# A change to a kernel

A Trainium2 kernel in raw Bass. Each change is traced through the code before it is run; then its result is given, and at the end why.

## The inputs

From the reference program:

~~~python
kernel_name = 'mk_xattn_ffn_d1_seqx_r4_38bf6c'
~~~

The reference program's inputs, by name, type and shape:

~~~text
x: float32 [4, 1024, 256]
ctx_1024: float32 [4, 154, 256]
L0_xattn_Wq: float32 [256, 256]
L0_xattn_Wk: float32 [256, 256]
L0_xattn_Wv: float32 [256, 256]
L0_xattn_Wp: float32 [256, 256]
L0_xattn_bp: float32 [256]
L0_xattn_ln_g: float32 [16]
L0_xattn_ln_b: float32 [16]
L0_ffn_W_gate_router: float32 [256, 8]
L0_ffn_expert_bias: float32 [8]
L0_ffn_Wg: float32 [8, 256, 192]
L0_ffn_Wu: float32 [8, 256, 192]
L0_ffn_Wd: float32 [8, 192, 256]
L0_ffn_Wg_s: float32 [256, 192]
L0_ffn_Wu_s: float32 [256, 192]
L0_ffn_Wd_s: float32 [192, 256]
~~~

## The kernel

This version passes the check below. Parts that the changes do not touch are left out, as marked.

~~~python
from contextlib import ExitStack
import concourse.bass as bass
from concourse import mybir
from concourse.bass import ds
import numpy as np
F32 = mybir.dt.float32
F16 = mybir.dt.float16
I32 = mybir.dt.int32
ALU = mybir.AluOpType
ACT = mybir.ActivationFunctionType
AX = mybir.AxisListType.X
P = 128
B, N, D = 4, 1024, 256
# ... lines 14 to 16 left out
G = H // GH
GW = GH * HD
KT = B + 1
R_ = M - P
CH = GH + 1
TT = 2
QH = 512
NB = B * N // QH
UNITS = NB * G
PIECES = B * N // (TT * P)
EARLY = 3
LATE = PIECES - 2
TILES = B * N // P
E, F = 8, 192
# ... lines 31 to 36 stand in the diff
GUARD = 64.0
NOWHERE = B * N
SPARE = (SLOTS - 2 * TILES) * P
QUADS = TILES // 4
PARTS = 4
PT = TILES // PARTS
PP = PIECES // PARTS
REGION = B * N + P
NOROW = E * REGION
ROWS = NOROW + SPARE
BIG = 1e30
BASE = 16
def quads(eng, tiles, body):
    body(0)
# ... lines 51 to 56 stand in the diff
          gate_c, x2_cols, sorted_rows, out):
    ctx = ExitStack()
    with ctx:
        def sb(name, shape, dt=F32):
            return ctx.enter_context(nc.sbuf_tensor(name, shape, dt))
        def ps(name, shape, dt=F32):
            return ctx.enter_context(nc.psum_tensor(name, shape, dt))
        def sem(name):
            return ctx.enter_context(nc.semaphore(name))
        def views(memory, *shapes):
            at, out_ = 0, []
            for shape in shapes:
                n_ = int(np.prod(shape))
                v_ = memory[:, at:at + n_]
                if len(shape) == 2:
                    v_ = v_.rearrange("p (a b) -> p a b", a=shape[0])
                if len(shape) == 3:
                    v_ = v_.rearrange("p (a b c) -> p a b c", a=shape[0], b=shape[1])
                out_.append(v_)
                at += n_
            return out_
# ... lines 78 to 88 left out
        X1 = sb("X1", [P, TILES, D])
        XR = sb("XR", [P, TILES, ROW])
        LGT = sb("LGT", [P, PP // 2, P])
        X2T = sb("X2T", [P, 2, TT * D])
        experts = sb("experts", [P, KC * E * 2 * F + FC * E * D])
        attn = sb("attn", [P, 2 * CH * QH + 3 * G * QH // 2])
        scores_in = sb("scores_in", [P, 2 * G * KT * P // 2 + 2 * B * G * P // 2])
        VS = sb("VS", [P, B, H, 2 * HD])
        VR = sb("VR", [P, B, G, GW])
        ON = sb("ON", [P, 2, 2 * HD])
        OR_ = sb("OR", [P, GH, HD])
        bias = sb("bias", [P, KT, H])
        biasR = sb("biasR", [P, B, G])
        guard = sb("guard", [P, 4])
        x_in = sb("x_in", [P, 2, KC, TT * P])
        OTT = sb("OTT", [P, 3, QH])
        rec = sb("rec", [P, 2, QH])
# ... lines 106 to 112 stand in the diff
        nq = sb("nq", [P, TT, G, GH, HD])
        qs = sb("qs", [P, TT, G, GH, 2, HD], F16)
        ostat = sb("ostat", [P, TT, 6])
        omv = sb("omv", [P, TT, 2])
        oln = sb("oln", [P, TT])
        orr = sb("orr", [P, TT])
        late_mv = sb("late_mv", [P, PIECES - LATE, TT, 2])
        late_r = sb("late_r", [P, PIECES - LATE, TT])
        pmem = attn[:, 0:2 * CH * QH]
        Pb = pmem.rearrange("p (a c n) -> p a c n", a=2, c=CH)
        qT = attn[:, 2 * CH * QH:].bitcast(F16).rearrange("p (a g n) -> p a g n", a=3, g=G)
        k_words = 2 * G * KT * P // 2
        KT_ = scores_in[:, 0:k_words].bitcast(F16).rearrange("p (l g n) -> p l g n", l=2, g=G)
        KR = scores_in[:, k_words:].bitcast(F16).rearrange("p (l g b n) -> p l g b n", l=2, g=G, b=B)
        scr = experts[:, :]
        khat_f, ktmp_f, kbias_f, khl_f, cen, wq_raw, wkv_sb, kss, kln, kr, gco = views(
            scr, (KT * D,), (KT * D,), (KT * D,), (2 * KT * D,), (KC, D), (KC, D), (KC, 2 * D), (KT * H,), (KT * H,), (KT * H,), (4, HD))
        khat, ktmp, kbias = (a.rearrange("p (r d) -> p r d", d=HD) for a in (khat_f, ktmp_f, kbias_f))
        khl = khl_f.bitcast(F16).rearrange("p (l t h a d) -> p l t h a d", l=2, t=KT, h=H, a=2)
# ... lines 132 to 142 stand in the diff
        gate = gate.bitcast(I32)
        spare_at = spare_at.bitcast(I32)
        xs_col, hs0, hs1, gs0, gs1 = views(scores_in[:, :], (2, 4, D), (2, 4, P), (2, 2, P), (4, P), (4, P))
        x_col, act_g, h_in, h_col = views(scores_in[:, :], (4, D), (4, F), (2, F), (4, D))
        x_row, y_out = views(VS[:, :, :, :].rearrange("p b h d -> p (b h d)"), (4, ROW), (4, D)) if False else (
            views(VS[:, :, :, :].rearrange("p b h d -> p (b h d)"), (4, ROW))[0], VR[:, :, :, :].rearrange("p b g d -> p (b g) d").rearrange(
                "p (k q) d -> p k (q d)", k=4))
        bankS = ps("bankS", [P, GH, 512])
        bankV = ps("bankV", [P, 512])
        bankD = ps("bankD", [P, 512])
        bankQ = ps("bankQ", [P, 512])
# ... lines 154 to 222 left out
        r_based = sem("r_based")
        spares = sem("spares")
        aside_n = {e_.engine: sem(f"aside{n_}") for n_, e_ in enumerate((nc.sync, nc.scalar, nc.vector, nc.gpsimd))}
# ... lines 226 to 244 left out
        f_ld = {k: [sem(f"{k}_ld{i}") for i in range(2)] for k in kinds_}
        f_xt, f_xc, f_gu, f_si, f_h, f_ht, f_hc, f_y, f_yd = (
            {k: sem(f"{k}_{n_}") for k in kinds_} for n_ in ("xt", "xc", "gu", "si", "h", "ht", "hc", "y", "yd"))
        e_dst = sem("e_dst")
        e_chain = sem("e_chain")
        y_st = [sem(f"y_st{i}") for i in range(4)]
# ... lines 251 to 256 left out
        def row_bank(h):
            return (bankV[:, :], bankD[:, :])[h]
# ... lines 259 to 273 left out
        def _(sp):
# ... lines 275 to 289 left out
            for b, (t0, t1) in enumerate(((EARLY * TT, 16), (16, TILES))):
                sp.dma_start(X1[:, t0:t1, :], x_t[:, t0:t1]).then_inc(x_rows[b + 1], 16)
            for dst, src in ((tri, tri_c[0]), (ones, tri_c[1]), (ebias, e_bias.partition_broadcast(P)), (rev, rev_c), (region, reg_c), (carry, reg_c),
                             (tokens, tok_c)):
# ... lines 294 to 322 left out
            def spare_rows(e):
                at = sp.value_load(spare_at[0:1, e:e + 1], min_val=0, max_val=NOROW - P)
                sp.dma_start(sorted_rows.rearrange("s p r -> (s p) r")[ds(at, P), :], fill_c[0]).then_inc(spare_in, 16)
# ... lines 326 to 333 left out
            for dst, src in ((tstart, tst_c), (gates_at, gate_c)):
# ... lines 335 to 346 left out
            for e in range(E):
                spare_rows(e)
            for a in range(QUADS - 3, QUADS):
                set_out(a)
            sp.wait_ge(spare_in, 16 * E)
            for i in range(4):
                sp.wait_ge(scat[i], 16 * (2 * TILES // 4))
            sp.wait_ge(routed, 1)
            sp.wait_ge(nowhere_set, 16)
            def load_rows(a):
                for h in range(2):
                    if not isinstance(a, int) or a >= 1:
                        sp.wait_ge(f_xt["e"], 2 * a + (h - 1))
                        sp.wait_ge(e_dst, 2 * a + (h - 1))
                    aside(sp)
                    for k in (2 * h, 2 * h + 1):
                        at = sp.value_load(rowt[0:1, ds(4 * a + k, 1)], min_val=0, max_val=ROWS // P - 1)
# ... lines 364 to 370 stand in the diff
                pool.dma_start(early_x[n], xT.rearrange("(k p) t -> p k t", p=P)[:, :, 256 * n:256 * (n + 1)]).then_inc(x_early[n], 16)
            def load(n):
                pool.wait_ge(u_ready, 1 if n == EARLY + 1 else n - 1)
                pool.dma_start(x_in[:, n % 2, :, :], xT.rearrange("(k p) t -> p k t", p=P)[:, :, 256 * n:256 * (n + 1)]).then_inc(x_ld[n % 2], 16)
            for a_ in range(2):
                for c in range(2):
                    pool.memset(ON[:, a_, c * HD:(c + 1) * HD], float(a_ == c))
            pool.memset(KR[:, :, :, :, :], 0.0)
            pool.memset(VS[:, :, :, :], 0.0).then_inc(v_zero, 1)
            load(EARLY + 1)
            load(EARLY)
            pool.wait_ge(k_norm, 1)
            pool.wait_ge(k_co, 1)
            pool.tensor_tensor(kbias, khat, gco[:, 1, :].unsqueeze(1).to_broadcast([P, KT * H, HD]), ALU.mult).then_inc(k_bp, 1)
            pool.wait_ge(k_fin, 1)
            keys_h = ktmp.rearrange("p (t h) d -> p t h d", t=KT)
            for a_ in range(2):
                pool.wait_ge(k_hl, a_ + 1)
                last = pool.tensor_tensor(khl[:, 1, :, :, a_, :], keys_h, khl[:, 0, :, :, a_, :], ALU.subtract)
# ... lines 390 to 392 left out
            for j in range(GH):
                for b in range(B):
                    if j + b > 0:
                        pool.wait_ge(b_rem, B * j + b)
                    pool.tensor_copy(biasR[32 * j:32 * j + 32, b, :].unsqueeze(2),
# ... lines 398 to 410 left out
            def biased(m):
                pool.wait_ge(qv_ready, m + 1)
                pool.tensor_tensor(X1[:, TT * m:TT * m + TT], X1[:, TT * m:TT * m + TT],
                                   bp_sb[:, :].unsqueeze(1).to_broadcast([P, TT, D]), ALU.add).then_inc(bias_done, 1)
# ... lines 415 to 418 left out
            for i in range(4):
                at = SPARE // 4 * i
                pool.dma_start(out[B * N + at:B * N + at + SPARE // 4].rearrange("(a p) d -> a p d", p=P), fill_c[2 * i:2 * i + 2, :, 0:D]).then_inc(y_st[i], 16)
# ... lines 422 to 429 left out
            def scattered(c, j):
                t, k = PT * c + j // 2, j % 2
                scatter(XR[:, t, :], pos[:, k, t:t + 1])
# ... lines 433 to 445 left out
            for j in range(2 * PT):
# ... lines 447 to 450 left out
            for j in range(2 * PT):
                if j % 4 == 0:
                    landed()
                scattered(2, j)
            pool.wait_ge(placed, 4)
            pool.wait_ge(x2_ready, LATE)
            pool.wait_ge(l_x2, len(late))
            for j in range(2 * PT):
                if j % 4 == 0:
                    landed()
                scattered(3, j)
            pool.wait_ge(out_set, 16 * QUADS)
# ... lines 463 to 469 stand in the diff
                for k in range(min(i, 2)):
                    landed = pool.value_load(gate[0:1, k, i:i + 1], min_val=BASE, max_val=BASE + 4 * SLOTS)
                    pool.wait_ge(y_st[(i - 1 - k) % 4], landed)
                    aside(pool)
                pool.indirect_dma_start(out, bass.IndirectOffsetOnAxis(ap=dest[:, i:i + 1], axis=0), y_out[:, i % 4], None,
                                        bounds_check=B * N + SPARE - 1, oob_is_err=True, compute_op=ALU.add).then_inc(y_st[i % 4], 16)
        @block.scalar
        def _(act):
            act.preload_act_table_set("natural_log_exp_and_others")
            def square(n):
# ... lines 480 to 490 left out
            def high(n):
# ... lines 492 to 494 left out
                act.activation(qs[:, :, :, :, 0, :].rearrange("p t g j d -> p (t g j) d"),
                               nq[:, :, :, :, :].rearrange("p t g j d -> p (t g j) d"), ACT.Copy).then_inc(q_hi, 1)
            def columns_out(n):
                act.wait_ge(qt_ready, n + 1)
                act.activation(qT[:, (n // 2) % 3, :, 256 * (n % 2):256 * (n % 2) + 256],
                               q_bank(n).bitcast(F16).rearrange("p (g t) -> p g t", g=G), ACT.Copy).then_inc(q_done, 1)
            def turned(i):
                hl, g = halves[i]
                act.wait_ge(kt_rd, i + 1)
                act.activation(KT_[:, hl, g, :], turn_bank[i % 3].bitcast(F16)[:, 0:KT * P], ACT.Copy).then_inc(kt_act, 1)
            def value_rows(b2):
# ... lines 506 to 509 left out
                for a_ in range(2):
                    act.activation(dst[:, :, :, a_, a_ * HD:(a_ + 1) * HD], src[:, :, :, a_, :], ACT.Copy).then_inc(v_rows, 1)
# ... lines 512 to 525 left out
            for a_ in range(2):
                act.activation(khl[:, 0, :, :, a_, :], keys_h, ACT.Copy).then_inc(k_hl, 1)
# ... lines 528 to 568 left out
            def out_columns(m):
# ... lines 570 to 572 left out
                act.activation(X2T[:, m % 2, :], bankR[:, :], ACT.Copy).then_inc(x2t_sb, 1)
            def logit_exps(c):
# ... lines 575 to 577 left out
                rows = (bankR if c < PARTS - 1 else bankD)[:, 0:PT * 32].rearrange("p (t e) -> p t e", e=32)
                act.activation(ex, rows[:, :, 0:E], ACT.Exp, scale=-1.0).then_inc(r_exp, 1)
# ... lines 580 to 620 left out
                shared_first(a)
                shared_second(a)
            out_root(LATE - 1)
            denominators(UNITS - 2)
            shared_first(0)
            out_columns(LATE - 1)
            act.preload_act_table_set("natural_log_exp_and_others")
            for k, m in enumerate(late):
                act.wait_ge(l_ov, k + 1)
                act.activation(late_r[:, k], late_mv[:, k, :, 1], ACT.Ln).then_inc(l_ln, 1)
                act.wait_ge(l_ln, k + 1)
                act.activation(late_r[:, k], late_r[:, k], ACT.Exp, scale=-0.5).then_inc(l_or, 1)
            def columns(a):
                for h in range(2):
                    act.wait_ge(f_xt["e"], 2 * a + (h + 1))
                    act.activation(x_col[:, 2 * h:2 * h + 2], row_bank(h).rearrange("p (t c) -> p t c", t=2), ACT.Copy) \
# ... lines 637 to 643 stand in the diff
                        act.activation(act_g[:, k], gate_bank(k)[:, 0:F], ACT.Silu).then_inc(f_si[kind], 1)
                    if more(a, tiles):
                        columns(a + 1)
                return gates
            for k, m in enumerate(late):
                act.wait_ge(l_xt, k + 1)
                act.wait_ge(x2t_st[k], 16 * (LATE // 2))
                act.activation(X2T[:, k, :], late_bank[k], ACT.Copy).then_inc(l_xs, 1)
            shared_second(0)
            shared(1)
            logit_exps(PARTS - 1)
            for a in range(2, QUADS):
                shared(a)
            columns(0)
            quads(act, SLOTS, ffn("e", SLOTS))
        @block.tensor
        def _(pe):
            def times_two(bank, width, columns, weights):
                for t in range(TT):
                    for k in range(KC):
                        last = pe.matmul(bank[:, t * width:(t + 1) * width], columns(t, k), weights[:, k, :], start=(k == 0), stop=(k == KC - 1))
# ... lines 665 to 670 left out
            def values(b2):
                if b2 >= 3:
                    pe.wait_ge(v_rows, 2)
                for b in range(2):
                    for k in range(KC):
                        at = (2 * b2 + b + (1 if b2 >= 2 else 0)) * P
                        last = pe.matmul(value_bank[b2 % 3][:, b * D:(b + 1) * D], c_x[:, k, at:at + P],
# ... lines 678 to 765 left out
            def weighted(u):
# ... lines 767 to 771 left out
                at = [(GW * (u % 2) + 32 * c, GW * (1 - u % 2) + 32 * c) for c in range(2)]
                ones_r = OR_[:, :, :].rearrange("p j d -> p (j d)")
                for a_ in range(2):
                    for c, (v_at, d_at) in enumerate(at):
                        pe.matmul(bankV[v_at:v_at + 32, :], VS[:, b, GH * g + 2 * c + a_, :], Pb[:, u % 2, 2 * c + a_, :], start=(a_ == 0), stop=False)
                    for c, (v_at, d_at) in enumerate(at):
                        pe.matmul(bankD[d_at:d_at + 32, :], ON[:, a_, :], Pb[:, u % 2, 2 * c + a_, :], start=(a_ == 0), stop=False)
                for c, (v_at, d_at) in enumerate(at):
                    pe.matmul(bankV[v_at:v_at + 32, :], VR[:, b, g, 32 * c:32 * c + 32], Pb[:, u % 2, GH, :], start=False, stop=True)
                for c, (v_at, d_at) in enumerate(at):
# ... lines 782 to 800 left out
            def counts(c, bank):
# ... lines 802 to 804 left out
                pe.matmul(bank[:, TT * E:TT * E + E], tri, total, start=True, stop=True)
                pe.matmul(bank[:, TT * E + E:TT * E + 2 * E], ones, total, start=True, stop=True).then_inc(r_sum, 1)
# ... lines 807 to 816 left out
            for n in range(NB):
                for g in range(G):
# ... lines 819 to 831 left out
                    else:
                        m = 2 * n - 2 + g // 2
                        if m >= 0:
# ... lines 835 to 837 left out
                            else:
# ... lines 839 to 841 left out
                                if c >= 1 and step == 2:
                                    pe.wait_ge(r_based, c)
# ... lines 844 to 858 left out
            def shared_down(a):
# ... lines 860 to 863 left out
                half = P // 2
                for t in range(2):
                    for r, bank in enumerate(banks):
                        pe.matmul(bank[:, t * D:(t + 1) * D], hs0[:, a % 2, 2 * r + t], wds_sb[:, 0, :], start=True, stop=False)
                    for r, bank in enumerate(banks):
                        rows = slice(half * r, half * r + half)
# ... lines 870 to 882 left out
                pe.wait_ge(l_x2, k + 1)
                turn_two(late_bank[k], XR[:, TT * m:TT * m + TT]).then_inc(l_xt, 1)
            shared_up(1, 1)
            pe.wait_ge(l_xs, 2)
            logits(late_bank[0]).then_inc(l_lg, 1)
            shared_down(0)
            shared_up(1, 2)
            pe.wait_ge(l_done, 1)
            logit_rows(late_bank[1])
            pe.wait_ge(o_done, LATE // 2)
            counts(2, bankR)
            def expert(tile):
                return pe.value_load(etile[0:1, ds(tile, 1)], min_val=0, max_val=E - 1)
            def transposes(a, h):
                pe.wait_ge(f_ld["e"][h], 32 * a + 32)
                for t in range(2):
                    for k in range(KC):
                        last = pe.transpose(row_bank(h)[:, (t * KC + k) * P:(t * KC + k + 1) * P], x_row[:, 2 * h + t, k * P:(k + 1) * P], id32[:, :])
                last.then_inc(f_xt["e"], 1)
            def ffn(kind, tiles):
                def four(a):
                    def up(k, e_):
                        if k % 2 == 0:
                            pe.wait_ge(f_xc["e"], 2 * a + (k // 2 + 1))
                        for c in range(KC):
                            rhs = wgu_sb[:, c, ds(e_, 1), :].rearrange("p o f -> p (o f)")
                            last = pe.matmul(gate_bank(k)[:, 0:2 * F], x_col[:, k, c * P:(c + 1) * P], rhs, start=(c == 0), stop=(c == KC - 1))
                        last.then_inc(f_gu[kind], 1)
                    def turn(k):
                        pe.wait_ge(f_h[kind], 4 * a + (k + 1))
                        for c in range(FC):
                            last = pe.transpose((bankQ, bankR)[k % 2][0:FP, c * P:(c + 1) * P], h_in[:, k % 2, c * FP:(c + 1) * FP], id32[:, :])
                        last.then_inc(f_ht[kind], 1)
                    def down(k, e_):
                        pe.wait_ge(f_hc[kind], 4 * a + (k + 1))
                        if k >= 2 or not isinstance(a, int) or a >= 1:
                            pe.wait_ge(f_yd[kind], 4 * a + (k - 1))
                        for c in range(FC):
                            rhs = wd_sb[0:FP, c, ds(e_, 1), :].rearrange("p o d -> p (o d)")
# ... lines 922 to 931 stand in the diff
                        if k >= 2:
# ... lines 933 to 943 stand in the diff
                shared_up(a, 1)
                if a == PARTS - 1:
                    counts(PARTS - 1, late_bank[0])
                shared_down(a - 1)
                shared_up(a, 2)
            for a in range(2, QUADS):
                shared(a)
            shared_down(QUADS - 1)
            pe.wait_ge(w_in, 16 * (KC + FC))
            pe.wait_ge(routed, 1)
            transposes(0, 0)
            transposes(0, 1)
            quads(pe, SLOTS, ffn("e", SLOTS))
        @block.vector
        def _(dve):
            link_n = [0]
            def link(ins):
                link_n[0] += 1
                ins.then_inc(pre, 1)
                dve.wait_ge(pre, link_n[0])
            each = lambda a, r: a.unsqueeze(1).to_broadcast([P, r, HD])
            dve.wait_ge(kv_in, 16 * 2)
            v = wkv_sb[:, :, 0:D].rearrange("p k (h d) -> p k h d", d=HD)
            link(dve.tensor_reduce(hmean[:, :, 0, :], v, AX, ALU.add))
            link(dve.tensor_scalar(hmean[:, :, 0, :], hmean[:, :, 0, :], 1.0 / HD, None, ALU.mult))
            for k in range(KC):
                last = dve.tensor_tensor(v[:, k], v[:, k], hmean[:, k, 0, :].unsqueeze(2).to_broadcast([P, H, HD]), ALU.subtract)
# ... lines 971 to 973 left out
            link(dve.tensor_reduce(hmean[:, :, 1, :], v, AX, ALU.add))
            link(dve.tensor_scalar(hmean[:, :, 1, :], hmean[:, :, 1, :], 1.0 / HD, None, ALU.mult))
            for k in range(KC):
                last = dve.tensor_tensor(wq_sb[:, k, :].rearrange("p (h d) -> p h d", d=HD), v[:, k],
                                         hmean[:, k, 1, :].unsqueeze(2).to_broadcast([P, H, HD]), ALU.subtract)
            last.then_inc(w_h, 1)
            dve.wait_ge(g_in, 16 * 4)
            link(dve.tensor_scalar(gco[:, 0:2, :], gb[:, :, :], SCALE, None, ALU.mult))
            link(dve.tensor_tensor(gco[:, 1, :], gco[:, 1, :], gb[:, 0, :], ALU.mult))
            dve.tensor_tensor(gco[:, 0, :], gco[:, 0, :], gb[:, 0, :], ALU.mult)
            link(dve.tensor_tensor(gco[:, 2, :], gb[:, 1, :], gb[:, 1, :], ALU.mult))
            link(dve.tensor_reduce(gco[:, 3, 0:1], gco[:, 2, :], AX, ALU.add))
            dve.tensor_scalar(gco[:, 3, 1:2], gco[:, 3, 0:1], SCALE, None, ALU.mult).then_inc(k_co, 1)
            dve.tensor_copy(OR_[:, :, :], own_sb[:, :].unsqueeze(2).to_broadcast([P, GH, HD]))
            def stats(t0, tiles):
                for t in range(tiles):
                    last = dve.bn_stats(xstat[:, t, :], X1[:, t0 + t, :])
                link(last)
                for t in range(tiles):
                    last = dve.bn_aggr(xmv[:, t, :], xstat[:, t, :])
                link(last)
                link(dve.tensor_scalar(qeps[:, 0:tiles], xmv[:, 0:tiles, 1], EPS, EPS, ALU.add, ALU.mult))
            def spreads(n, at):
# ... lines 997 to 999 left out
                link(dve.tensor_reduce(qss[:, n % 2], squares(n).rearrange("p (h d) -> p h d", d=HD), AX, ALU.add))
                for t in range(TT):
                    last = dve.tensor_scalar(qss[:, n % 2, t * H:(t + 1) * H], qss[:, n % 2, t * H:(t + 1) * H], 1.0 / HD,
                                             qeps[:, at + t:at + t + 1], ALU.mult, ALU.add)
                last.then_inc(qv_ready, 1)
            def queries(n):
# ... lines 1006 to 1009 left out
                dve.tensor_tensor(nq_h, q_bank(n).rearrange("p (h d) -> p h d", d=HD),
                                  qr[:, n % 2].unsqueeze(2).to_broadcast([P, TT * H, HD]), ALU.mult).then_inc(nq_ready, 1)
                hi, lo = (qs[:, :, :, :, l, :].rearrange("p t g j d -> p (t g j) d") for l in range(2))
                dve.wait_ge(q_hi, n + 1)
                dve.tensor_tensor(lo, nq_h, hi, ALU.subtract).then_inc(qs_ready, 1)
# ... lines 1015 to 1018 left out
            def value_rest(b2):
                dve.wait_ge(v_rd, b2 + 3)
                for b in range(2):
                    dve.tensor_tensor(VR[:, 2 * b2 + b].rearrange("p g (j d) -> p g j d", d=HD),
                                      value_bank[(b2 + 2) % 3][:, b * D:(b + 1) * D].rearrange("p (g j d) -> p g j d", g=G, d=HD),
                                      own_sb[:, :].unsqueeze(1).unsqueeze(3).to_broadcast([P, G, GH, HD]), ALU.mult).then_inc(v_rest, 1)
            dve.wait_ge(k_sq, 1)
            link(dve.tensor_reduce(kss, ktmp, AX, ALU.add))
            dve.tensor_scalar(kss, kss, 1.0 / HD, EPS, ALU.mult, ALU.add).then_inc(k_ss, 1)
# ... lines 1028 to 1030 left out
            dve.tensor_tensor(khat, key_bank.rearrange("p (r d) -> p r d", d=HD), kr.unsqueeze(2).to_broadcast([P, KT * H, HD]), ALU.mult) \
# ... lines 1032 to 1034 left out
            link(dve.tensor_tensor(ktmp, khat, each(gco[:, 0, :], KT * H), ALU.mult))
# ... lines 1036 to 1040 left out
            link(dve.tensor_reduce(bias_f, kbias, AX, ALU.add))
# ... lines 1042 to 1049 left out
            link(dve.tensor_reduce(kss, khat, AX, ALU.add))
            dve.tensor_scalar(kss, kss, float(HD), 1e-30, ALU.mult, ALU.add).then_inc(gu_in, 1)
# ... lines 1052 to 1057 left out
            dve.tensor_reduce(guard[:, 0:1], kr, AX, ALU.max).then_inc(k_u, 1)
            queries(2)
            dve.wait_ge(u_all, 1)
            link(dve.tensor_scalar(guard[:, 2:3], guard[:, 1:2], -1.0, GUARD, ALU.mult, ALU.add))
# ... lines 1062 to 1068 left out
            def norm(u):
# ... lines 1070 to 1074 left out
                link(dve.tensor_tensor(rec[:, 1], bankD[:, :], rec[:, 0], ALU.mult))
                link(dve.scalar_tensor_tensor(out=rec[:, 1], in0=rec[:, 1], scalar=-2.0, in1=rec[:, 0], op0=ALU.add, op1=ALU.mult))
                for at in (0, GW):
                    dve.scalar_tensor_tensor(out=OTT[at:at + GW, (u // 2) % 3, :], in0=bankV[at:at + GW, :], scalar=-1.0,
                                             in1=rec[GW - at:2 * GW - at, 1], op0=ALU.mult, op1=ALU.mult).then_inc(pv_norm, 1)
# ... lines 1080 to 1091 left out
            def out_rows(m):
# ... lines 1093 to 1095 left out
                for t in range(TT):
                    last = dve.tensor_scalar(XR[:, TT * m + t, 0:D], X1[:, TT * m + t], omv[:, t, 0:1], orr[:, t:t + 1], ALU.subtract, ALU.mult)
# ... lines 1098 to 1101 left out
            tile_of = lambda a: a.unsqueeze(2).to_broadcast([P, PT, E])
            of_e = lambda a: a.unsqueeze(1).to_broadcast([P, PT, E])
            def scored(c):
# ... lines 1105 to 1107 left out
                link(dve.tensor_scalar(ex, ex, 1.0, None, ALU.add))
                link(dve.reciprocal(sc, ex))
                link(dve.tensor_tensor(sbias, sc, of_e(ebias), ALU.add))
            def best(k):
                link(dve.tensor_reduce(small[:, 1], sbias, AX, ALU.max))
                link(dve.tensor_tensor(cand, sbias, tile_of(small[:, 1]), ALU.is_equal))
                link(dve.tensor_tensor(cand, cand, of_e(rev), ALU.mult))
                link(dve.tensor_reduce(small[:, 2 + k], cand, AX, ALU.max))
            def taken(k):
                oh = (oh1, oh2)[k]
                link(dve.tensor_tensor(oh, cand, tile_of(small[:, 2 + k]), ALU.is_equal))
                link(dve.tensor_tensor(cand, oh, sc, ALU.mult))
                link(dve.tensor_reduce(small[:, 4 + k], cand, AX, ALU.add))
                if k == 0:
                    link(dve.scalar_tensor_tensor(out=sbias, in0=oh, scalar=-BIG, in1=sbias, op0=ALU.mult, op1=ALU.add))
            def counted(c):
                link(dve.tensor_tensor(cum_a, oh1, oh2, ALU.add))
                a_, b_ = cum_a, cum_b
                for step_ in (1, 2, 4):
                    dve.tensor_copy(b_[:, 0:step_], a_[:, 0:step_])
                    link(dve.tensor_tensor(b_[:, step_:], a_[:, step_:], a_[:, 0:PT - step_], ALU.add))
                    a_, b_ = b_, a_
                if c >= 1:
                    dve.wait_ge(r_sum, c)
                dve.tensor_copy(total, a_[:, PT - 1, :]).then_inc(r_tot, 1)
            def weights():
                link(dve.tensor_tensor(slot, cum_b, oh1, ALU.subtract))
                link(dve.tensor_tensor(slot, slot, oh2, ALU.subtract))
                link(dve.tensor_tensor(small[:, 6], small[:, 4], small[:, 5], ALU.add))
                link(dve.tensor_scalar(small[:, 6], small[:, 6], 1e-20, None, ALU.add))
                link(dve.reciprocal(small[:, 7], small[:, 6]))
                link(dve.tensor_tensor(wts, small[:, 4:6], small[:, 7].unsqueeze(1).to_broadcast([P, 2, PT]), ALU.mult))
            def sums_of(c, bank):
# ... lines 1141 to 1146 stand in the diff
                for k, oh in enumerate((oh1, oh2)):
                    link(dve.tensor_tensor(cand, slot, oh, ALU.mult))
                    link(dve.tensor_reduce(pos_f[:, k], cand, AX, ALU.add))
                link(dve.tensor_copy(pos[:, :, PT * c:PT * c + PT], pos_f))
                link(dve.tensor_copy(XR[:, PT * c:PT * c + PT, D], tokens[:, PT * c:PT * c + PT]))
                link(dve.tensor_copy(XR[:, PT * c:PT * c + PT, D + 2:D + 4].rearrange("p t k -> p k t"), wts))
                dve.tensor_scalar(XR[:, PT * c:PT * c + PT, D + 1], small[:, 2], -1.0, float(E), ALU.mult, ALU.add).then_inc(placed, 1)
            for n in range(NB):
                for g in range(G):
                    u, pc = G * n + g, q_piece(n, g)
                    if g % 2 == 0:
# ... lines 1158 to 1202 left out
            def rows_of(k, m):
                dve.wait_ge(l_or, k + 1)
                for t in range(TT):
                    last = dve.tensor_scalar(XR[:, TT * m + t, 0:D], X1[:, TT * m + t], late_mv[:, k, t, 0:1], late_r[:, k, t:t + 1],
                                             ALU.subtract, ALU.mult)
                last.then_inc(l_x2, 1)
            def spare_rows():
                dve.wait_ge(t_in, 16 * 2)
                link(dve.tensor_tensor(count[:, 0], carry, region, ALU.subtract))
                n_i = count[:, 1].bitcast(I32)
                link(dve.tensor_scalar(n_i, count[:, 0], float(P - 1), None, ALU.add))
                link(dve.tensor_scalar(n_i, n_i, 7, 7, ALU.arith_shift_right, ALU.logical_shift_left))
                link(dve.tensor_copy(padded, n_i))
                dve.tensor_copy(spare_at, carry).then_inc(spares, 1)
            def tile_tables():
                a_, b_ = padded, sums[:, 0]
                for n_, step_ in enumerate((1, 2, 4)):
                    dve.tensor_copy(b_[:, 0:step_], a_[:, 0:step_])
                    link(dve.tensor_tensor(b_[:, step_:], a_[:, step_:], a_[:, 0:E - step_], ALU.add))
                    a_, b_ = b_, sums[:, 1 - n_ % 2]
# ... lines 1223 to 1234 stand in the diff
                link(dve.tensor_copy(rowt, behind))
                link(dve.tensor_scalar(etf, etf, float(E - 1), None, ALU.min))
                dve.tensor_copy(etile, etf).then_inc(routed, 1)
            def places(a):
                for h in range(2):
                    dve.wait_ge(f_ld["e"][h], 32 * a + 32)
                    aside(dve)
                    of_row = lambda c: x_row[:, 2 * h:2 * h + 2, D + c]
                    dve.tensor_copy(dest[:, ds(4 * a + 2 * h, 2)], of_row(0))
                    dve.tensor_tensor(sel[:, 0], of_row(1), etf[:, ds(4 * a + 2 * h, 2)], ALU.is_equal).then_inc(e_chain, 1)
                    dve.wait_ge(e_chain, 4 * a + (2 * h + 1))
                    dve.tensor_tensor(sel[:, 1], sel[:, 0], of_row(2), ALU.mult)
                    dve.scalar_tensor_tensor(out=sel[:, 2], in0=sel[:, 0], scalar=-1.0, in1=of_row(3), op0=ALU.add, op1=ALU.mult).then_inc(e_chain, 1)
                    dve.wait_ge(e_chain, 4 * a + (2 * h + 2))
                    aside(dve)
                    dve.tensor_tensor(w_slot[:, ds(4 * a + 2 * h, 2)], sel[:, 1], sel[:, 2], ALU.subtract).then_inc(e_dst, 1)
            def ffn(kind, tiles):
                def four(a):
                    def inner(k):
                        dve.wait_ge(f_si[kind], 4 * a + (k + 1))
                        if k >= 2 or not isinstance(a, int) or a >= 1:
                            dve.wait_ge(f_ht[kind], 4 * a + (k - 1))
                        dve.tensor_tensor(h_in[:, k % 2], act_g[:, k], gate_bank(k)[:, F:2 * F], ALU.mult).then_inc(f_h[kind], 1)
                    def columns(k):
                        dve.wait_ge(f_ht[kind], 4 * a + (k + 1))
                        aside(dve)
                        dve.tensor_copy(h_col[0:FP, k], (bankQ, bankR)[k % 2][0:FP, 0:D]).then_inc(f_hc[kind], 1)
                    def result(k):
                        dve.wait_ge(f_y[kind], 4 * a + (k + 1))
                        if not isinstance(a, int) or a >= 1:
                            dve.wait_ge(y_st[k], BASE + 16 * a)
                        dve.wait_ge(e_dst, 2 * a + (k // 2 + 1))
                        aside(dve)
                        w_k = w_slot[:, ds(4 * a + k, 1)]
                        dve.tensor_tensor(y_out[:, k], down_bank(k), w_k.to_broadcast([P, D]), ALU.mult).then_inc(f_yd[kind], 1)
                    inner(0)
                    inner(1)
                    columns(0)
# ... lines 1273 to 1286 stand in the diff
                for r, bank in enumerate((bankS[:, 3, :], bankQ[:, :])):
                    xt = X1[:, 4 * a + 2 * r:4 * a + 2 * r + 2]
                    dve.tensor_tensor(xt, xt, bank.rearrange("p (t d) -> p t d", t=2), ALU.add).then_inc(s_yd, 1)
            def shared_first(a):
                dve.wait_ge(s_gu, 3 * a + 2)
                dve.wait_ge(s_si, 2 * a + 1)
                if a >= 2:
                    dve.wait_ge(s_y, a - 1)
                dve.tensor_tensor(hs0[:, a % 2], gs0, bankS[:, 1, :].rearrange("p (t c) -> p t c", t=4), ALU.mult).then_inc(s_h, 1)
            def shared_second(a):
                half = P // 2
                dve.wait_ge(s_gu, 3 * a + 3)
                dve.wait_ge(s_si, 2 * a + 2)
                for r in range(2):
                    last = dve.tensor_tensor(hs1[half * r:half * r + half, a % 2], gs1[0:half, 2 * r:2 * r + 2],
                                             bankS[half:P, 2, 2 * P * r:2 * P * r + 2 * P].rearrange("p (t c) -> p t c", t=2), ALU.mult)
# ... lines 1303 to 1324 left out
            scored(PARTS - 1)
# ... lines 1326 to 1332 left out
            counted(PARTS - 1)
            weights()
            shared_first(3)
            sums_of(PARTS - 1, late_bank[0])
            places_of(PARTS - 1)
# ... lines 1338 to 1347 left out
            quads(dve, SLOTS, ffn("e", SLOTS))
_OUT = (B, N, D)
def kernel(**inputs):
# ... lines 1351 to 1364 left out
    a["wr"] = np.concatenate([g["L0_ffn_W_gate_router"], np.zeros((D, 32 - E), np.float32)], axis=1)
# ... lines 1366 to 1375 left out
    gate, up, down = g["L0_ffn_Wg_s"], g["L0_ffn_Wu_s"], g["L0_ffn_Wd_s"]
    a["wgu_s"] = np.ascontiguousarray(np.concatenate([gate[:, :P], up[:, :P], gate[:, P:], up[:, P:]], axis=1))
    a["wd_s"] = np.ascontiguousarray(np.stack([down[:P], np.concatenate([down[P:], down[P:]])], axis=1))
    a["e_bias"] = g["L0_ffn_expert_bias"]
    row = np.arange(P)
    a["tri_c"] = np.stack([row[:, None] < row[None, :], np.ones((P, P), bool)]).astype(np.float32)
    a["rev_c"] = np.tile(np.arange(E, 0, -1, dtype=np.float32), (P, 1))
    a["reg_c"] = np.tile(np.arange(E, dtype=np.float32) * REGION, (P, 1))
    a["tok_c"] = (np.arange(TILES)[None, :] * P + row[:, None]).astype(np.float32)
    a["tst_c"] = np.tile(np.arange(SLOTS, dtype=np.float32) * P, (P, 1))
    a["fill_c"] = np.zeros((SPARE // P, P, ROW), np.float32)
    a["fill_c"][:, :, D] = NOWHERE + np.arange(SPARE).reshape(-1, P)
    i = np.arange(SLOTS)
    a["gate_c"] = np.tile(np.stack([BASE + 16 * ((i - 1) // 4), BASE + 16 * ((i - 2) // 4)]).astype(np.float32), (P, 1, 1))
# ... lines 1390 to 1397 left out
~~~

## The check

Each version is built for the chip and then run in the instruction-level simulator with its race detector on. The run must end, and the outputs must be finite and agree with the reference within bounds. A version can fail by a data race, a semaphore race, a deadlock, NaN or inf, wrong values, a read of memory that it has not written, or a refusal by the build. The simulator fills memory that was never written with NaN and refuses most reads of bytes that still belong to an earlier tile. The race detector takes semaphore waits and drains, with what follows from them, as order. Queue order serves between TensorE's matmuls and transposes, except in the row-tile case below; on another engine it does not order a compute instruction's write after an earlier compute instruction's read, whatever the distance. It also counts as data races, when nothing orders them, two engines on one PSUM bank and 32-partition quadrant, reads included; two matmuls from different row tiles of one tiling mode into one bank and quadrant; and two Pool instructions in which different Q7 cores both read or both write the same 16 partitions, the cores being counted from each operand's start partition. A wait on an engine's compute instruction covers its earlier compute instructions. Most reads of SBUF or PSUM bytes last written under another tensor's name are refused, padding included.

## Change 1, to the kernel above

~~~diff
--- before.py
+++ after.py
@@ -31,6 +31,7 @@
 FC = 2
 FP = F // FC
 SLOTS = 2 * TILES + E
+USED = SLOTS - 1
 ROW = D + 4
 SCALE = 8.0 / HD
 EPS = 1e-5
@@ -51,6 +52,8 @@
     with eng.Fori(1, tiles // 4 - 1) as a:
         body(a)
     body(tiles // 4 - 1)
+def of_four(a, tiles):
+    return min(4, USED - 4 * a) if isinstance(a, int) else 4
 def more(a, tiles):
     return not (isinstance(a, int) and a == tiles // 4 - 1)
 def build(nc, x, xT, ctxT, wq, wkv, wp, bp, ln_g, ln_b, centre, ident, ident16, own, wr, wgu, wd, wgu_s, wd_s, e_bias, tri_c, rev_c, reg_c, tok_c, tst_c, fill_c,
@@ -106,7 +109,7 @@
         xstat = sb("xstat", [P, EARLY * TT, 6])
         xmv = sb("xmv", [P, EARLY * TT, 2])
         qeps = sb("qeps", [P, EARLY * TT])
-        route = sb("route", [P, 2 * P + 3 * E + TILES + 9 * PT * E + 8 * PT + 3 * E + 4 * PT + 2 * TILES])
+        route = sb("route", [P, 2 * P + 3 * E + TILES + 9 * PT * E + 8 * PT + 4 * E + 4 * PT + 2 * TILES])
         qss = sb("qss", [P, 2, TT * H])
         qln = sb("qln", [P, 2, TT * H])
         qr = sb("qr", [P, 2, TT * H])
@@ -132,11 +135,11 @@
         c_x, = views(XR[:, :, :].rearrange("p t r -> p (t r)"), (KC, (KT + B) * P))
         early_x = [x_in[:, 0], x_in[:, 1], OTT[:, 0, 0:KC * TT * P].rearrange("p (k t) -> p k t", k=KC)]
         wgu_sb, wd_sb = views(experts[:, :], (KC, E, 2 * F), (FC, E, D))
-        (tri, ones, ebias, rev, region, tokens, ex, sc, sbias, cand, oh1, oh2, cum_a, cum_b, slot, small, carry, total, base, pos_f, pos, wts) = views(
-            route[:, :], (P,), (P,), (E,), (E,), (E,), (TILES,), *[(PT, E)] * 9, (8, PT), (E,), (E,), (E,), (2, PT), (2, TILES), (2, PT))
+        (tri, ones, ebias, rev, region, tokens, ex, sc, sbias, cand, oh1, oh2, cum_a, cum_b, slot, small, carry, total, base, half, pos_f, pos, wts) = views(
+            route[:, :], (P,), (P,), (E,), (E,), (E,), (TILES,), *[(PT, E)] * 9, (8, PT), (E,), (E,), (E,), (E,), (2, PT), (2, TILES), (2, PT))
         pos = pos.bitcast(I32)
-        (tstart, gates_at, wide, etf, etile, behind, rowt, sel, w_slot, dest, gate, flags, count, padded, sums, spare_at) = views(
-            attn[:, :], (SLOTS,), (2, SLOTS), (SLOTS, E), (SLOTS,), (SLOTS,), (SLOTS,), (SLOTS,), (3, 2), (SLOTS,), (SLOTS,), (2, SLOTS), (2, SLOTS), (2, E), (E,), (2, E), (E,))
+        (tstart, gates_at, wide, etf, etile, behind, rowt, sel, w_slot, dest, gate, flags, count, padded, sums, spare_at, wide_h, of_half, step_h, early) = views(
+            attn[:, :], (SLOTS,), (2, SLOTS), (SLOTS, E), (SLOTS,), (SLOTS,), (SLOTS,), (SLOTS,), (3, 2), (SLOTS,), (SLOTS,), (2, SLOTS), (2, SLOTS), (2, E), (E,), (2, E), (E,), (SLOTS, E), (SLOTS,), (E,), (SLOTS,))
         etile = etile.bitcast(I32)
         rowt = rowt.bitcast(I32)
         dest = dest.bitcast(I32)
@@ -364,7 +367,7 @@
                         sp.dma_start(x_row[:, k], sorted_rows[ds(at, 1), :, :].rearrange("o p r -> p (o r)")).then_inc(f_ld["e"][h], 16)
             quads(sp, SLOTS, load_rows)
             for i in range(4):
-                sp.wait_ge(y_st[i], BASE + 4 * SLOTS)
+                sp.wait_ge(y_st[i], BASE + 16 * len(range(i, USED, 4)))
         @block.gpsimd
         def _(pool):
             for n in range(EARLY):
@@ -463,7 +466,7 @@
             for k in range(4):
                 pool.wait_ge(y_st[k], BASE)
             pool.wait_ge(routed, 1)
-            for i in range(SLOTS):
+            for i in range(USED):
                 pool.wait_ge(f_yd["e"], i + 1)
                 if i >= 3:
                     pool.wait_ge(y_st[(i - 3) % 4], BASE + 16 * ((i - 3) // 4 + 1))
@@ -637,7 +640,7 @@
                         .then_inc(f_xc["e"], 1)
             def ffn(kind, tiles):
                 def gates(a):
-                    for k in range(4):
+                    for k in range(of_four(a, tiles)):
                         act.wait_ge(f_gu[kind], 4 * a + (k + 1))
                         if not isinstance(a, int) or a >= 1:
                             act.wait_ge(f_h[kind], 4 * a + (k - 3))
@@ -922,10 +925,11 @@
                             last = pe.matmul(down_bank(k), h_col[0:FP, k, c * P:(c + 1) * P], rhs,
                                              start=(c == 0), stop=(c == FC - 1))
                         last.then_inc(f_y[kind], 1)
+                    tiles_ = of_four(a, tiles)
                     e_ = [expert(4 * a)] + [None] * 3
-                    for k in range(4):
+                    for k in range(tiles_):
                         up(k, e_[k])
-                        if k < 3:
+                        if k < tiles_ - 1:
                             e_[k + 1] = expert(4 * a + (k + 1))
                         if k >= 1:
                             turn(k - 1)
@@ -933,11 +937,11 @@
                             down(k - 2, e_[k - 2])
                     if more(a, tiles):
                         transposes(a + 1, 0)
-                    turn(3)
-                    down(2, e_[2])
+                    turn(tiles_ - 1)
+                    down(tiles_ - 2, e_[tiles_ - 2])
                     if more(a, tiles):
                         transposes(a + 1, 1)
-                    down(3, e_[3])
+                    down(tiles_ - 1, e_[tiles_ - 1])
                 return four
             def shared(a):
                 shared_up(a, 0)
@@ -1141,6 +1145,9 @@
                 dve.wait_ge(r_sum, c + 1)
                 link(dve.tensor_tensor(base, carry, bank[:, TT * E:TT * E + E], ALU.add))
                 dve.tensor_tensor(carry, carry, bank[:, TT * E + E:TT * E + 2 * E], ALU.add).then_inc(r_based, 1)
+                if c == PARTS // 2 - 1:
+                    dve.wait_ge(r_based, c + 1)
+                    link(dve.tensor_tensor(half, carry, region, ALU.subtract))
             def places_of(c):
                 dve.wait_ge(r_based, c + 1)
                 link(dve.tensor_tensor(slot, slot, of_e(base), ALU.add))
@@ -1223,12 +1230,24 @@
                 ends = a_
                 link(dve.tensor_tensor(wide, tstart.unsqueeze(2).to_broadcast([P, SLOTS, E]), ends.unsqueeze(1).to_broadcast([P, SLOTS, E]), ALU.is_ge))
                 link(dve.tensor_reduce(etf, wide, AX, ALU.add))
+                dve.tensor_tensor(step_h[:, 0:E - 1], half[:, 1:E], half[:, 0:E - 1], ALU.subtract)
+                link(dve.tensor_scalar(step_h[:, E - 1:E], half[:, E - 1:E], -1.0, None, ALU.mult))
+                link(dve.tensor_tensor(wide_h, wide, step_h.unsqueeze(1).to_broadcast([P, SLOTS, E]), ALU.mult))
+                link(dve.tensor_reduce(of_half, wide_h, AX, ALU.add))
+                link(dve.tensor_scalar(of_half, of_half, half[:, 0:1], None, ALU.add))
                 link(dve.tensor_tensor(wide, wide, padded.unsqueeze(1).to_broadcast([P, SLOTS, E]), ALU.mult))
                 link(dve.tensor_reduce(behind, wide, AX, ALU.add))
                 link(dve.tensor_tensor(behind, tstart, behind, ALU.subtract))
                 for k in range(2):
                     last = dve.tensor_scalar(flags[:, k], behind, float(P * (k + 1)), 16.0, ALU.is_lt, ALU.mult)
                 link(last)
+                link(dve.tensor_tensor(of_half, behind, of_half, ALU.subtract))
+                dve.tensor_scalar(early, of_half, float(-P), None, ALU.is_le)
+                link(dve.tensor_scalar(of_half, of_half, 0.0, None, ALU.is_ge))
+                for k in range(2):
+                    both, at = wide_h[:, k + 1:, k], flags[:, k, k + 1:]
+                    link(dve.tensor_tensor(both, early[:, k + 1:], of_half[:, 0:SLOTS - 1 - k], ALU.mult))
+                    link(dve.scalar_tensor_tensor(out=at, in0=both, scalar=0.5, in1=at, op0=ALU.is_lt, op1=ALU.mult))
                 link(dve.tensor_tensor(gate, flags, gates_at, ALU.add))
                 link(dve.scalar_tensor_tensor(out=behind, in0=etf, scalar=float(REGION), in1=behind, op0=ALU.mult, op1=ALU.add))
                 link(dve.tensor_scalar(behind, behind, 1.0 / P, None, ALU.mult))
@@ -1273,14 +1292,18 @@
                     inner(2)
                     columns(1)
                     result(0)
-                    inner(3)
+                    four_ = of_four(a, tiles) == 4
+                    if four_:
+                        inner(3)
                     columns(2)
                     result(1)
-                    columns(3)
+                    if four_:
+                        columns(3)
                     result(2)
                     if more(a, tiles):
                         places(a + 1)
-                    result(3)
+                    if four_:
+                        result(3)
                 return four
             def shared_result(a):
                 dve.wait_ge(s_y, a + 1)
~~~

### Trace

1. The hunks, in order.
   - `USED = SLOTS - 1`.
   - `of_four` gives the number of tiles in a quad.
   - `route` grows by E words for `half`.
   - The `attn` views gain `wide_h`, `of_half`, `step_h`, `early`.
   - SP's final `y_st` waits use per-lane counts.
   - Pool's scatter loop runs `USED` times.
   - ScalarE's `gates`, TensorE's `four` and VectorE's `four` shorten the last quad (PSUM banks unchanged; `f_*` semaphores).
   - `sums_of` saves `half` at c = 1.
   - `tile_tables` computes the half tables and thins `flags`, which feed `gate`.

2. Is 71 slots enough? TILES = 32 and SLOTS = 72. There are 8192 routed rows. Each of 8 experts pads by at most 127 rows, so the padded total is at most 9208 rows. That is 71.9 tiles, hence 71 whole ones. Slot 71 only ever held filler rows, so dropping it loses nothing.

3. Final waits. Lanes 0, 1, 2 hold slots 0..68, 1..69, 2..70, which is 18 stores each: 16 + 288 = 304. Lane 3 holds 3..67, which is 17 stores: 16 + 272 = 288. These equal the base 16 from the zero fill plus one 16 per scatter. Pool at i = 70 waits `f_yd` at 71, and VectorE posts 17·4 + 3 = 71. The counts agree.

4. The last quad, a = 17, has `of_four` = min(4, 71 - 68) = 3. For a = 0 it is 4, and for the register index it is 4.
   - TensorE runs up0, up1, turn0, up2, turn1, down0, turn(2), down(1), down(2). Each tile is turned and lowered once.
   - ScalarE runs three Silu steps, matching the three `f_gu` increments.
   - VectorE runs inner 0..2, columns 0..2 and result 0..2. `columns(2)` waits `f_ht` at 71, which turn(2) posts. `result(2)` waits `f_y` at 71, which down(2) posts.
   - SP still loads all four rows, and both halves' `f_ld` waits (32·17 + 32) are met.
   No wait is left without its increment.

5. Space and aliasing. `route` gains 8 words in both the allocation and the view list. The old `attn` tables take 72 + 144 + 576 + 288 + 6 + 72 + 72 + 144 + 144 + 16 + 8 + 16 + 8 = 1566 words. The new ones add 576 + 72 + 8 + 72 = 728, giving 2294. `pmem` alone has 2·CH·512 words, and with CH = 5 one `Pb` half is 2560. The new tables therefore stay in the first `Pb` half, like the old ones, and under the name `attn`. The waits that separate attention from the tables are partly left out, so no finding rests on them.

6. `half` before its first read. At c = 1 the carry update increments `r_based` to 2, the added wait asks for 2, and the subtract is linked. The c = 2 carry update comes after that link. The name `half` inside `shared_second` is local to that function. This read is ordered.

7. Values of `of_half`. `wide[i,e]` is 1 where expert e ends at or before the slot. Adding the steps for e < etf to `half[0]` gives `half[etf]`. For etf = 8 the sum is half[0] + (half[7] - half[0]) - half[7] = 0, so filler slots get `behind` itself and can never be early. The two `step_h` writes are disjoint, and the link on the second covers the first. `wide_h` is linked before `wide` is overwritten.

8. Does thinning the flags drop a needed wait? Positions grow with part, since `base` comes from `carry`. A slot with behind + 128 ≤ half holds only tokens below 2048 and no padding. A slot with behind ≥ half holds only later tokens, or padding at rows from NOWHERE up. The two destination sets are disjoint, so two accumulating scatters there may overlap. The slices match: for k = 0, 71 entries of `early[1:]` against `of_half[0:71]`; for k = 1, 70 against 70. Where the flag becomes 0, the gate asks for the previous store of that lane, whose completion the i - 3 rule already waited for. Lane reuse is still ordered by that rule.

9. Neighbours of each added VectorE instruction. Three lines stand together:
   `link(dve.tensor_tensor(of_half, behind, of_half, ALU.subtract))`
   `dve.tensor_scalar(early, of_half, float(-P), None, ALU.is_le)`
   `link(dve.tensor_scalar(of_half, of_half, 0.0, None, ALU.is_ge))`
   The first is linked, so `early` reads a finished `of_half`. The second carries no increment and no wait follows it. The third overwrites all 72 words of `of_half` on every partition, which are the same bytes the second reads. Is anything between them? `link` issues its instruction first, then increments `pre`, then waits, so the third's own wait comes after the third. The second is therefore not known complete when the third is issued.

10. Could queue order serve? The check grants that only to TensorE. On VectorE it does not order a write after an earlier read. The Trainium skill's VectorE page describes a DRAIN between operations but warns that it does not make same-engine dependencies safe in the read-after-write case. It states no exemption that the checker here would honour. The checker's stated rule decides, and the pair is an unordered read and write of one address range. Neither `early` nor `of_half` lies behind a left-out line: the three lines are contiguous in the diff.

11. The pairs around it. `step_h` to `wide_h` is linked. `both` is linked before `at`, and `at` is linked before the next k. k = 1 writes a different column of `wide_h`. `gate` follows a link. The unlinked `early` write is covered by the link of the third instruction, so its later read is ordered. Only the write over `of_half` stands open.

12. Weighing. The counts, the shortened quad, the half-token argument and the space all close. The one fault is the unlinked read of `of_half` by `early` directly before the in-place overwrite. It is in straight-line code that runs once on every schedule, before any scatter of the expert phase. No hang or refusal is seen ahead of it, and the values would probably come out right in order. The forecast is a data race report on `of_half` inside `attn`.

Verdict before the run: it fails with a data race (chance of passing: 7 in 100).

### Result

The version passed the check. It also gave the right result on a Trainium2 chip.

## Why change 1 passed

A near version deadlocked:

~~~text
DeadlockException: Deadlock detected!
simulate(): machine quiescent with 14 timeline(s) still parked — deadlock:
  The program has branches, so an instruction said to be still to come may never run.
  Core 0: PE is stuck at I-5738 (Matmult, kernel.py:905): e_ld1 (Sem210) is 560 and must be >= 576. Everything found on this core that adds to it has run; SP I-504 (DMACopy, kernel.py:367) is the last in program order.
  Core 0: DVE is stuck at I-7341 (EventSemaphore, just before kernel.py:1265): e_ld1 (Sem210) is 560 and must be >= 576. Everything found on this core that adds to it has run; SP I-504 (DMACopy, kernel.py:367) is the last in program order.
[cut]
~~~

From that version to this one (the hunks that bear on the fault; one other is left out):

~~~diff
--- before.py
+++ after.py
@@ -363,5 +363,5 @@
                         sp.wait_ge(e_dst, 2 * a + (h - 1))
                     aside(sp)
-                    for k in range(2 * h, min(2 * h + 2, of_four(a, SLOTS))):
+                    for k in (2 * h, 2 * h + 1):
                         at = sp.value_load(rowt[0:1, ds(4 * a + k, 1)], min_val=0, max_val=ROWS // P - 1)
                         sp.dma_start(x_row[:, k], sorted_rows[ds(at, 1), :, :].rearrange("o p r -> p (o r)")).then_inc(f_ld["e"][h], 16)
@@ -899,7 +898,6 @@
                 return pe.value_load(etile[0:1, ds(tile, 1)], min_val=0, max_val=E - 1)
             def transposes(a, h):
-                two = min(2, of_four(a, SLOTS) - 2 * h)
-                pe.wait_ge(f_ld["e"][h], 32 * a + 16 * two)
-                for t in range(two):
+                pe.wait_ge(f_ld["e"][h], 32 * a + 32)
+                for t in range(2):
                     for k in range(KC):
                         last = pe.transpose(row_bank(h)[:, (t * KC + k) * P:(t * KC + k + 1) * P], x_row[:, 2 * h + t, k * P:(k + 1) * P], id32[:, :])
@@ -1259,17 +1257,15 @@
             def places(a):
                 for h in range(2):
-                    two = min(2, of_four(a, SLOTS) - 2 * h)
-                    dve.wait_ge(f_ld["e"][h], 32 * a + 16 * two)
+                    dve.wait_ge(f_ld["e"][h], 32 * a + 32)
                     aside(dve)
-                    of_row = lambda c: x_row[:, 2 * h:2 * h + two, D + c]
-                    dve.tensor_copy(dest[:, ds(4 * a + 2 * h, two)], of_row(0))
-                    dve.tensor_tensor(sel[:, 0, 0:two], of_row(1), etf[:, ds(4 * a + 2 * h, two)], ALU.is_equal).then_inc(e_chain, 1)
+                    of_row = lambda c: x_row[:, 2 * h:2 * h + 2, D + c]
+                    dve.tensor_copy(dest[:, ds(4 * a + 2 * h, 2)], of_row(0))
+                    dve.tensor_tensor(sel[:, 0], of_row(1), etf[:, ds(4 * a + 2 * h, 2)], ALU.is_equal).then_inc(e_chain, 1)
                     dve.wait_ge(e_chain, 4 * a + (2 * h + 1))
-                    dve.tensor_tensor(sel[:, 1, 0:two], sel[:, 0, 0:two], of_row(2), ALU.mult)
-                    dve.scalar_tensor_tensor(out=sel[:, 2, 0:two], in0=sel[:, 0, 0:two], scalar=-1.0, in1=of_row(3), op0=ALU.add, op1=ALU.mult) \
-                        .then_inc(e_chain, 1)
+                    dve.tensor_tensor(sel[:, 1], sel[:, 0], of_row(2), ALU.mult)
+                    dve.scalar_tensor_tensor(out=sel[:, 2], in0=sel[:, 0], scalar=-1.0, in1=of_row(3), op0=ALU.add, op1=ALU.mult).then_inc(e_chain, 1)
                     dve.wait_ge(e_chain, 4 * a + (2 * h + 2))
                     aside(dve)
-                    dve.tensor_tensor(w_slot[:, ds(4 * a + 2 * h, two)], sel[:, 1, 0:two], sel[:, 2, 0:two], ALU.subtract).then_inc(e_dst, 1)
+                    dve.tensor_tensor(w_slot[:, ds(4 * a + 2 * h, 2)], sel[:, 1], sel[:, 2], ALU.subtract).then_inc(e_dst, 1)
             def ffn(kind, tiles):
                 def four(a):
~~~

The easiest place to break is the shortened last quad. `return min(4, USED - 4 * a) if isinstance(a, int) else 4` gives 3 only for a Python integer.

`quads` passes the last body an integer, 17. But `transposes(a + 1, 1)` and `places(a + 1)` for quad 17 are issued from loop trip 16, where `a` is a register, so `of_four` returns 4 there.

In the near version SP's `load_rows(17)` got 3 and issued one load into half 1. That left `e_ld1` at 32·17 + 16 = 560. TensorE and VectorE waited for 32·17 + 32 = 576, as the message prints for both.

The passing version keeps `for k in (2 * h, 2 * h + 1):` and `pe.wait_ge(f_ld["e"][h], 32 * a + 32)`, so half 1 reaches 576. Only loops called with the quad's own index shrink: `gates`, TensorE's `four` and VectorE's `four`, with three tiles each. Pool's 71 scatters and SP's final waits of 304, 304, 304 and 288 match them.

Dropping slot 71 is sound for any routing: 8192 + 8·127 = 9208 rows hold at most 71 whole tiles. A flag is cleared only where one slot lies in the first half of the tokens and the other in the second half or padding.

The trace in hindsight. Steps 10 to 12 went wrong, on `dve.tensor_scalar(early, of_half, float(-P), None, ALU.is_le)` and the overwrite of `of_half` after it. Step 9 read the code correctly: the pair is real and no wait stands between the two. The stated rule for the check, read literally, makes it a race, yet the run reported none. Rule and result disagree here, and nothing printed explains why.

Step 10 carried the rule to a certain report. Step 11 left the write over `of_half` as the one open pair, and step 12 made it the forecast, with 7 in 100 for passing. The printed code does show that both instructions stream the same 72 words in the same order on one engine, so the values were at little risk. The VectorE page's stale case is a read after a write, not this one.

Step 4 closed the loads correctly but never asked which calls for quad 17 come from the register loop. That was the place to look: `more(a, tiles)` with `transposes(a + 1, 1)` and `places(a + 1)`. Recounted, steps 2, 3, 5, 7 and 8 hold.

To carry over. When a last loop trip is shortened by a test on a Python integer, check each producer and consumer of that trip for calls made one trip ahead with a register index, and compare the semaphore totals both sides use. An in-place overwrite right after a read on VectorE was not reported here, so such a pair alone does not make a race report certain.
